# Raw-Bass fused cross-attention and top-2 MoE feed-forward, with float32r hi/lo splits, hand-placed semaphores and phase-shared SBUF

A Trainium2 kernel in raw Bass, reviewed for correctness before it was run.

## The reference

~~~python
import numpy as np
import jax
import jax.numpy as jnp
def _softmax(x, axis=-1):
    return jax.nn.softmax(x, axis=axis)
def _gelu(x):
    return jax.nn.gelu(x, approximate=True)
def _silu(x):
    return jax.nn.silu(x)
def _sigmoid(x):
    return jax.nn.sigmoid(x)
def _layernorm(x, axis=-1, eps=1e-05):
    m = jnp.mean(x, axis=axis, keepdims=True)
    v = jnp.var(x, axis=axis, keepdims=True)
    return (x - m) / jnp.sqrt(v + eps)
def _scatter_add(tgt, idx, src, axis=0):
    return tgt.at[idx].add(src)
def _segment_sum(src, seg, n):
    return jax.ops.segment_sum(src, seg, n)
kernel_name = 'mk_xattn_ffn_d1_seqx_r8_9f8753'
def setup_inputs(seed: int=0):
    np.random.seed(seed)
    _w = jnp.asarray
    def _rec_inputs():
        import jax
        import jax.numpy as jnp
        _rk = jax.random.key(seed)
        x = -0.0003929 + 0.9999 * jax.random.normal(jax.random.fold_in(_rk, 1), (8, 256, 128), jnp.float32)
        _lenS = 256 - jax.random.randint(jax.random.fold_in(_rk, 7), (8,), 0, max(1, 256 // 4) + 1, jnp.int32)
        _lenS2 = 1601 - jax.random.randint(jax.random.fold_in(_rk, 8), (8,), 0, max(1, 1601 // 4) + 1, jnp.int32)
        _ctx_512P = jax.random.normal(jax.random.fold_in(_rk, 11), (8, 16, 64), jnp.float32)
        _ctx_512c = jax.random.dirichlet(jax.random.fold_in(_rk, 511), 0.3 * jnp.ones((16,), jnp.float32), (8, 1601))
        _ctx_512t = jnp.einsum('bsk,bkd->bsd', _ctx_512c, _ctx_512P)
        _ctx_512t = _ctx_512t * jax.lax.rsqrt(jnp.mean(jnp.square(_ctx_512t)) + 1e-12) * 0.953939
        ctx_512 = 4.13588e-05 + 0.999923 * (_ctx_512t + 0.3 * jax.random.normal(jax.random.fold_in(_rk, 611), (8, 1601, 64), jnp.float32))
        return (x, ctx_512)
    x, ctx_512 = _rec_inputs()
    def _L0_xattn_setup():
        import jax, jax.numpy as jnp
        import numpy as np
        B, LQ, LK = (8, 256, 256)
        QD, KD, VD = (128, 64, 64)
        key = jax.random.key(seed)
        ks = jax.random.split(key, 9)
        s = 0.02
        return {'query': jax.random.normal(ks[0], (B, LQ, QD), jnp.float32), 'key': jax.random.normal(ks[1], (B, LK, KD), jnp.float32), 'value': jax.random.normal(ks[2], (B, LK, VD), jnp.float32), 'Wq': jax.random.normal(ks[3], (QD, QD), jnp.float32) * s, 'bq': jnp.zeros((QD,), jnp.float32), 'Wk': jax.random.normal(ks[4], (KD, QD), jnp.float32) * s, 'bk': jnp.zeros((QD,), jnp.float32), 'Wv': jax.random.normal(ks[5], (VD, QD), jnp.float32) * s, 'bv': jnp.zeros((QD,), jnp.float32)}
    _L0_xattn_all = _L0_xattn_setup()
    _L0_xattn_in = {k: v for k, v in _L0_xattn_all.items() if k in ('Wq', 'bq', 'Wk', 'bk', 'Wv', 'bv')}
    del _L0_xattn_all
    def _L0_ffn_setup():
        import jax, jax.numpy as jnp
        import numpy as np
        D, H, O, E, TOPK = (128, 512, 128, 8, 2)
        B, S = (4, 128)
        key = jax.random.key(seed)
        ks = jax.random.split(key, 12)
        std = 0.02
        return {'hidden_states': jax.random.normal(ks[0], (B, S, D), dtype=jnp.float32), 'norm_weight': jnp.ones((D,), dtype=jnp.float32), 'router_w': jax.random.normal(ks[1], (E, D), dtype=jnp.float32) * std, 'sw1': jax.random.normal(ks[2], (D, H), dtype=jnp.float32) * (1.0 / np.sqrt(D)), 'sb1': jnp.zeros((H,), dtype=jnp.float32), 'sw2': jax.random.normal(ks[3], (H, O), dtype=jnp.float32) * (1.0 / np.sqrt(H)), 'sb2': jnp.zeros((O,), dtype=jnp.float32), 'ew1': jax.random.normal(ks[4], (E, D, H), dtype=jnp.float32) * (1.0 / np.sqrt(D)), 'eb1': jnp.zeros((E, H), dtype=jnp.float32), 'ew2': jax.random.normal(ks[5], (E, H, O), dtype=jnp.float32) * (1.0 / np.sqrt(H)), 'eb2': jnp.zeros((E, O), dtype=jnp.float32)}
    _L0_ffn_all = _L0_ffn_setup()
    _L0_ffn_in = {k: v for k, v in _L0_ffn_all.items() if k in ('norm_weight', 'router_w', 'sw1', 'sb1', 'sw2', 'sb2', 'ew1', 'eb1', 'ew2', 'eb2')}
    del _L0_ffn_all
    return {'x': x, 'ctx_512': ctx_512, 'L0_xattn_Wq': _L0_xattn_in['Wq'], 'L0_xattn_bq': _L0_xattn_in['bq'], 'L0_xattn_Wk': _L0_xattn_in['Wk'], 'L0_xattn_bk': _L0_xattn_in['bk'], 'L0_xattn_Wv': _L0_xattn_in['Wv'], 'L0_xattn_bv': _L0_xattn_in['bv'], 'L0_ffn_norm_weight': _L0_ffn_in['norm_weight'], 'L0_ffn_router_w': _L0_ffn_in['router_w'], 'L0_ffn_sw1': _L0_ffn_in['sw1'], 'L0_ffn_sb1': _L0_ffn_in['sb1'], 'L0_ffn_sw2': _L0_ffn_in['sw2'], 'L0_ffn_sb2': _L0_ffn_in['sb2'], 'L0_ffn_ew1': _L0_ffn_in['ew1'], 'L0_ffn_eb1': _L0_ffn_in['eb1'], 'L0_ffn_ew2': _L0_ffn_in['ew2'], 'L0_ffn_eb2': _L0_ffn_in['eb2']}
def reference(x, ctx_512, L0_xattn_Wq, L0_xattn_bq, L0_xattn_Wk, L0_xattn_bk, L0_xattn_Wv, L0_xattn_bv, L0_ffn_norm_weight, L0_ffn_router_w, L0_ffn_sw1, L0_ffn_sb1, L0_ffn_sw2, L0_ffn_sb2, L0_ffn_ew1, L0_ffn_eb1, L0_ffn_ew2, L0_ffn_eb2):
    import jax
    import jax.numpy as jnp
    def _L0_xattn_ref(query, key, value, Wq, bq, Wk, bk, Wv, bv):
        import jax, jax.numpy as jnp
        import numpy as np
        B, LQ, LK = (8, 256, 256)
        QD, KD, VD = (128, 64, 64)
        q = jnp.einsum('bld,de->ble', query, Wq) + bq
        k = jnp.einsum('bld,de->ble', key, Wk) + bk
        v = jnp.einsum('bld,de->ble', value, Wv) + bv
        scores = jnp.einsum('bqe,bke->bqk', q, k)
        attn = jax.nn.softmax(scores, axis=-1)
        out = jnp.einsum('bqk,bke->bqe', attn, v)
        return out
    def _L0_ffn_ref(hidden_states, norm_weight, router_w, sw1, sb1, sw2, sb2, ew1, eb1, ew2, eb2):
        import jax, jax.numpy as jnp
        import numpy as np
        D, H, O, E, TOPK = (128, 512, 128, 8, 2)
        B, S = (4, 128)
        b, s, d = hidden_states.shape
        var = jnp.mean(jnp.square(hidden_states), axis=-1, keepdims=True)
        normed = hidden_states * jax.lax.rsqrt(var + 1e-08) * norm_weight
        shared = jnp.maximum(normed @ sw1 + sb1, 0.0) @ sw2 + sb2
        flat = normed.reshape(-1, d)
        T = flat.shape[0]
        probs = jax.nn.sigmoid(flat @ router_w.T)
        scores, idx = jax.lax.top_k(probs, TOPK)
        w = scores / (jnp.sum(scores, axis=-1, keepdims=True) + 1e-06)
        comb = jnp.zeros((T, E), dtype=flat.dtype)
        comb = comb.at[jnp.arange(T)[:, None], idx].add(w)
        h = jnp.maximum(jnp.einsum('td,edh->teh', flat, ew1) + eb1[None, :, :], 0.0)
        eo = jnp.einsum('teh,eho->teo', h, ew2) + eb2[None, :, :]
        routed = jnp.einsum('teo,te->to', eo, comb)
        return shared + routed.reshape(b, s, -1)
    x = x + _L0_xattn_ref(_layernorm(x, axis=-1), ctx_512, ctx_512, L0_xattn_Wq, L0_xattn_bq, L0_xattn_Wk, L0_xattn_bk, L0_xattn_Wv, L0_xattn_bv)
    x = x + _L0_ffn_ref(_layernorm(x, axis=-1), L0_ffn_norm_weight, L0_ffn_router_w, L0_ffn_sw1, L0_ffn_sb1, L0_ffn_sw2, L0_ffn_sb2, L0_ffn_ew1, L0_ffn_eb1, L0_ffn_ew2, L0_ffn_eb2)
    return x
_drawn_inputs = setup_inputs
def setup_inputs(seed=0):
    import zlib
    import numpy as np
    out = dict(_drawn_inputs(seed))
    spreads = {'L0_xattn_bq': (0.0, 0.278),
     'L0_xattn_bk': (0.0, 0.8),
     'L0_xattn_bv': (0.0, 0.1),
     'L0_ffn_norm_weight': (1.0, 0.2),
     'L0_ffn_sb1': (0.0, 0.1),
     'L0_ffn_sb2': (0.0, 0.1),
     'L0_ffn_eb1': (0.0, 0.1),
     'L0_ffn_eb2': (0.0, 0.1)}
    factors = {}
    for name, (base, spread) in spreads.items():
        noise = np.random.default_rng([zlib.crc32(name.encode()), seed]).standard_normal(out[name].shape)
        drawn = base * np.exp(spread * noise) if base else spread * noise
        out[name] = jnp.asarray(drawn.astype(out[name].dtype))
    for name, factor in factors.items():
        out[name] = (out[name] * factor).astype(out[name].dtype)
    return out
~~~

## The kernel

A first version; none has passed the check yet.

The kernel runs a whole block, layernorm, cross-attention over 1601 context rows, and a routed plus shared feed-forward, as one program with a hand-written stream per engine. Each float32r matmul operand is split into a rounded part and a residual, so two or three fast passes keep close to fp32 accuracy. Batches are software-pipelined in pairs inside `Fori` loops. The buffers of the attention phase are released, and their addresses are used again for the routing and expert phases.

~~~python
from contextlib import ExitStack
import concourse.bass as bass
from concourse import mybir
F32 = mybir.dt.float32
F32R = mybir.dt.float32r
ALU = mybir.AluOpType
ACT = mybir.ActivationFunctionType
AX = mybir.AxisListType.X
P = 128
def wait(eng, sem, value):
    if not (isinstance(value, int) and value <= 0):
        eng.wait_ge(sem, value)
class Chain:
    def __init__(self, eng, sem):
        self.eng, self.sem, self.base, self.n = eng, sem, 0, 0
    def step(self, ins):
        ins.then_inc(self.sem, 1)
        self.n += 1
        self.eng.wait_ge(self.sem, self.base + self.n)
    def enter(self, i, per_round):
        self.first, self.per_round = self.n, per_round
        self.base = (i - 1) * per_round
    def leave(self, rounds):
        assert self.n == self.first + self.per_round, (self.n - self.first, self.per_round)
        self.base, self.n = 0, self.first + rounds * self.per_round
def xattn_moe_kernel(nc, x, ctx, Wq, bq, Wk, bk, Wv, bv, nw, router_w, sw1, sb1, sw2, sb2,
                     ew1, eb1, ew2, eb2, out):
    B, LQ, D = x.shape
    NK, KD = ctx.shape[1:]
    E, _, H = ew1.shape
    T = B * LQ
    NT = T // P
    HB = H // P
    KT = NK // P
    TAIL = NK - KT * P
    TAILE = TAIL + TAIL % 2
    NKT = KT + 1
    NE = E + 1
    CH = 512
    NC = T // CH
    BLK = NE * HB
    PAIRS = B // 2
    assert D == P and LQ == 2 * P and 2 * KD == P and T % CH == 0 and B % 2 == 0
    GROUPS = [(a, min(a + 4, NKT)) for a in range(0, NKT, 4)]
    NG = len(GROUPS)
    def tile_rows(j):
        return P if j < KT else TAIL
    xt = x.rearrange("b (s p) d -> p (b s) d", p=P)
    ot = out.rearrange("b (s p) d -> p (b s) d", p=P)
    comb_d = nc.dram_tensor("comb_scratch", (E, T), F32, kind="Internal").ap()
    with ExitStack() as st:
        def sb(name, shape, dt=F32, ctx_=None):
            return (ctx_ or st).enter_context(nc.sbuf_tensor(name, shape, dt))
        def sem(name):
            return st.enter_context(nc.semaphore(name))
        xa = sb("xa", [P, NT, D])
        xTh = sb("xTh", [P, T], F32R)
        xTl = sb("xTl", [P, T], F32R)
        Wh = sb("Wh", [P, NE, 2 * H], F32R)
        Wl = sb("Wl", [P, NE, 2 * H], F32R)
        ident = sb("ident", [P, P])
        cols = sb("cols", [P, BLK + 4])
        B1, BQ, BK, NW, SB2 = 0, BLK, BLK + 1, BLK + 2, BLK + 3
        eb2s = sb("eb2s", [E, D])
        lgT = sb("lgT", [E, T])
        combT = sb("combT", [E, T])
        rwTh = sb("rwTh", [P, E], F32R)
        rwTl = sb("rwTl", [P, E], F32R)
        ph1 = ExitStack()
        craw = [sb(f"craw{u}", [P, NKT, KD], F32, ph1) for u in range(2)]
        cnat = [sb(f"cnat{u}", [P, NKT, 2 * KD], F32R, ph1) for u in range(2)]
        cT = [sb(f"cT{u}", [P, KT * P + TAILE], F32R, ph1) for u in range(2)]
        probs = [sb(f"probs{s}", [P, NK + NK % 2], F32, ph1) for s in range(2)]
        pTh = sb("pTh", [P, NKT, P], F32R, ph1)
        pTl = sb("pTl", [P, NKT, P], F32R, ph1)
        wraw = [sb(f"wraw{u}", [P, 2 * H], F32, ph1) for u in range(2)]
        xn = sb("xn", [P, 2, D], F32, ph1)
        yn = sb("yn", [P, 2, D], F32, ph1)
        xnT = sb("xnT", [P, LQ], F32, ph1)
        qh = sb("qh", [P, LQ], F32R, ph1)
        ql = sb("ql", [P, LQ], F32R, ph1)
        oT = sb("oT", [P, P], F32, ph1)
        st6 = [sb(f"st6{i}", [P, 2, 6], F32, ph1) for i in range(2)]
        mv1 = [sb(f"mv1{u}", [P, 2, 2], F32, ph1) for u in range(2)]
        mv2 = sb("mv2", [P, 2, 2], F32, ph1)
        lnt = sb("lnt", [P, 8, 2], F32, ph1)
        mhalf = sb("mhalf", [P, 2], F32, ph1)
        eps1 = sb("eps1", [P, 2], F32, ph1)
        eps2 = sb("eps2", [P, 2], F32, ph1)
        zero = sb("zero", [P, 1], F32, ph1)
        mx = sb("mx", [P, 4], F32, ph1)
        nbias = [sb(f"nbias{s}", [P, 1], F32, ph1) for s in range(2)]
        rsum = [sb(f"rsum{s}", [P, 2], F32, ph1) for s in range(2)]
        rinv = sb("rinv", [P, 2], F32, ph1)
        cq = [sb(f"cq{u}", [P, 2], F32, ph1) for u in range(2)]
        rows = sb("rows", [BLK + 4, P], F32, ph1)
        wq_s = sb("wq_s", [P, D], F32, ph1)
        wk_s = sb("wk_s", [KD, D], F32, ph1)
        wv2 = sb("wv2", [P, D], F32, ph1)
        rw_s = sb("rw_s", [E, D], F32, ph1)
        bvB = sb("bvB", [P, D], F32, ph1)
        wqT = sb("wqT", [P, D], F32, ph1)
        wk2T = sb("wk2T", [P, 2 * KD + 1], F32, ph1)
        wqk = sb("wqk", [P, 2 * KD + 1], F32, ph1)
        rwT = sb("rwT", [P, E], F32, ph1)
        bqk = sb("bqk", [P, 2], F32, ph1)
        bqrep = sb("bqrep", [P, P], F32, ph1)
        ph1.close()
        comb = sb("comb", [P, NT, E])
        ph2 = ExitStack()
        lowi = sb("lowi", [P, E, E], F32, ph2)
        pr = sb("pr", [P, NT, E], F32, ph2)
        rk = [sb(f"rk{i}", [P, NT, E, E], F32, ph2) for i in range(2)]
        rank = sb("rank", [P, NT, E], F32, ph2)
        den = sb("den", [P, NT], F32, ph2)
        ph2.close()
        cb = sb("cb", [P, E, T])
        rl = [sb(f"rl{i}", [P, CH]) for i in range(2)]
        hh = [sb(f"hh{j}", [P, CH], F32R) for j in range(HB)]
        hl = [sb(f"hl{j}", [P, CH], F32R) for j in range(HB)]
        acc = sb("acc", [P, CH])
        tmp = [sb(f"tmp{i}", [P, CH]) for i in range(2)]
        fin = sb("fin", [P, CH])
        outs = sb("outs", [P, CH // P, D])
        ps = st.enter_context(nc.psum_tensor("ps", [P, 8, 512], F32))
        S = ps[:, 0:4, :].rearrange("p a b -> p (a b)")
        PT = [ps[:, 4, :], ps[:, 5, :]]
        PV = ps[:, 6, 0:P]
        MI = ps[:, 7, :]
        x_in0, x_in1, setup_in = sem("x_in0"), sem("x_in1"), sem("setup_in")
        ctx_in = [sem("ctx_in0"), sem("ctx_in1")]
        w_in = [sem("w_in0"), sem("w_in1")]
        consts = sem("consts")
        setT, setT_out = sem("setT"), sem("setT_out")
        setM, setM_out = sem("setM"), sem("setM_out")
        c_split = sem("c_split")
        w_split = sem("w_split")
        pool_chain, dve_chain = sem("pool_chain"), sem("dve_chain")
        stats1, stats2 = sem("stats1"), sem("stats2")
        ln1, ln2 = sem("ln1"), sem("ln2")
        cT_full, cT_out = sem("cT_full"), sem("cT_out")
        xnT_full, xnT_out = sem("xnT_full"), sem("xnT_out")
        q_full, qh_out, q_out = sem("q_full"), sem("qh_out"), sem("q_out")
        s_done = sem("s_done")
        bias_done = sem("bias_done")
        exp_done = sem("exp_done")
        pt_full, pth_out, ptl_out = sem("pt_full"), sem("pth_out"), sem("ptl_out")
        pv_done, oT_out = sem("pv_done"), sem("oT_out")
        o_done, x1_out = sem("o_done"), sem("x1_out")
        yT_full, yTh_out, yT_out = sem("yT_full"), sem("yTh_out"), sem("yT_out")
        lg_full = sem("lg_full")
        lgT_full, lgT_out = sem("lgT_full"), sem("lgT_out")
        xb_out, bqk_out = sem("xb_out"), sem("bqk_out")
        nexp, comb_done, combT_full, combT_out = sem("nexp"), sem("comb_done"), sem("combT_full"), sem("combT_out")
        comb_st, cb_in0, cb_in1 = sem("comb_st"), sem("cb_in0"), sem("cb_in1")
        up_done, relu_out, hh_out, split_out = sem("up_done"), sem("relu_out"), sem("hh_out"), sem("split_out")
        down_done = sem("down_done")
        acc_first, tmp_out, acc_out = sem("acc_first"), sem("tmp_out"), sem("acc_out")
        fin_out, finT_full, outs_out, out_st = sem("fin_out"), sem("finT_full"), sem("outs_out"), sem("out_st")
        low_done = sem("low_done")
        block = st.enter_context(nc.Block())
        @block.sync
        def _(sp):
            def load_ctx(b, u):
                nc.sync.dma_start(craw[u][:, 0:KT, :], ctx[b, 0:KT * P, :].rearrange("(p j) d -> p j d", j=KT)).then_inc(ctx_in[u], 16)
                nc.sync.dma_start(craw[u][0:TAIL, KT, :], ctx[b, KT * P:NK, :]).then_inc(ctx_in[u], 16)
            def load_weights(w1, w2, u):
                nc.sync.dma_start(wraw[u][:, 0:H], w1).then_inc(w_in[u], 16)
                nc.sync.dma_start(wraw[u][:, H:2 * H].rearrange("p (j o) -> p j o", j=HB),
                                  w2.rearrange("(j p) o -> p j o", p=P)).then_inc(w_in[u], 16)
            nc.sync.dma_start(xa[:, 0:4, :], xt[:, 0:4, :]).then_inc(x_in0, 16)
            nc.sync.dma_start(wq_s[:], Wq).then_inc(setup_in, 16)
            nc.sync.dma_start(wk_s[:], Wk).then_inc(setup_in, 16)
            nc.sync.dma_start(rows[0:E * HB, :], eb1.rearrange("e (j p) -> (e j) p", p=P)).then_inc(setup_in, 16)
            nc.sync.dma_start(rows[E * HB:BLK, :], sb1.rearrange("(j p) -> j p", p=P)).then_inc(setup_in, 16)
            for r, v in ((BQ, bq), (BK, bk), (NW, nw), (SB2, sb2)):
                nc.sync.dma_start(rows[r:r + 1, :], v.rearrange("(a p) -> a p", a=1)).then_inc(setup_in, 16)
            nc.sync.dma_start(rw_s[:], router_w).then_inc(setup_in, 16)
            nc.sync.dma_start(wv2[0:KD, :], Wv).then_inc(setup_in, 16)
            nc.sync.dma_start(wv2[KD:P, :], Wv).then_inc(setup_in, 16)
            nc.sync.dma_start(bvB[:], bv.partition_broadcast(P)).then_inc(setup_in, 16)
            nc.sync.dma_start(eb2s[:], eb2).then_inc(setup_in, 16)
            sp.wait_ge(consts, 1)
            load_ctx(0, 0)
            load_ctx(1, 1)
            nc.sync.dma_start(xa[:, 4:NT, :], xt[:, 4:NT, :]).then_inc(x_in1, 16)
            load_weights(sw1, sw2, 0)
            load_weights(ew1[0], ew2[0], 1)
            def batch(b, u, last):
                if not last:
                    wait(sp, c_split, b + 1)
                    load_ctx(b + 2, u)
                if not (last and u == 1):
                    wait(sp, w_split, b + 1)
                    load_weights(ew1[b + 1], ew2[b + 1], u)
            batch(0, 0, False)
            batch(1, 1, False)
            with sp.Fori(1, PAIRS - 1) as i:
                batch(2 * i, 0, False)
                batch(2 * i + 1, 1, False)
            batch(B - 2, 0, True)
            batch(B - 1, 1, True)
            sp.wait_ge(combT_out, 1)
            nc.sync.dma_start(comb_d, combT[:]).then_inc(comb_st, 16)
            sp.wait_ge(comb_st, 16)
            sp.wait_ge(w_split, NE)
            nc.sync.dma_start(cb[:, :, 0:CH], comb_d[:, 0:CH].partition_broadcast(P)).then_inc(cb_in0, 16)
            for c in range(1, NC):
                nc.sync.dma_start(cb[:, :, c * CH:(c + 1) * CH],
                                  comb_d[:, c * CH:(c + 1) * CH].partition_broadcast(P)).then_inc(cb_in1, 16)
            with sp.Fori(0, NC) as c:
                sp.wait_ge(outs_out, c + 1)
                nc.sync.dma_start(ot[:, bass.ts(c, CH // P), :], outs[:]).then_inc(out_st, 16)
            sp.wait_ge(out_st, 16 * NC)
        @block.gpsimd
        def _(pool):
            ch = Chain(pool, pool_chain)
            gp = nc.gpsimd
            gp.memset(craw[0][:, KT, :], 0.0)
            gp.memset(craw[1][:, KT, :], 0.0).then_inc(consts, 1)
            ch.step(gp.memset(ident[:], 0.0))
            gp.affine_select(out=ident[:], in_=ident[:], compare_op=ALU.not_equal, fill=1.0, base=0,
                             pattern=[[-1, P]], channel_multiplier=1).then_inc(consts, 1)
            gp.memset(eps1[:], 1e-5)
            gp.memset(eps2[:], 1e-8)
            gp.memset(zero[:], 0.0)
            ch.step(gp.memset(mhalf[:], -0.5))
            def split_ctx(b, k, first=False):
                wait(pool, ctx_in[k], (b + (2 - k)) * 16)
                if not first:
                    wait(pool, pv_done, NG * 2 * (b - 1))
                ch.step(gp.tensor_tensor(cnat[k][:, :, 0:KD], craw[k][:],
                                         zero[:].unsqueeze(2).broadcast_to([P, NKT, KD]), ALU.add))
                gp.tensor_tensor(cnat[k][:, :, KD:2 * KD], craw[k][:], cnat[k][:, :, 0:KD].bitcast(F32),
                                 ALU.subtract).then_inc(c_split, 1)
            def split_weights(e, n, u):
                wait(pool, w_in[u], (n + (2 - u)) * 16)
                ch.step(gp.tensor_tensor(Wh[:, e, :], wraw[u][:], zero[:].broadcast_to([P, 2 * H]), ALU.add))
                gp.tensor_tensor(Wl[:, e, :], wraw[u][:], Wh[:, e, :].bitcast(F32), ALU.subtract).then_inc(w_split, 1)
            def norm1(b, k, first=False):
                pool.wait_ge(stats1, b + 1)
                if not first:
                    pool.wait_ge(xnT_full, b)
                gp.tensor_tensor(lnt[:, 0, :], mv1[k][:, :, 1], eps1[:], ALU.add)
                ch.step(gp.tensor_tensor(xn[:], xa[:, bass.ts(b, 2), :],
                                         mv1[k][:, :, 0].unsqueeze(2).broadcast_to([P, 2, D]), ALU.subtract))
                ch.step(gp.tensor_tensor(lnt[:, 1, :], lnt[:, 0, :], mhalf[:], ALU.pow))
                gp.tensor_tensor(xn[:], xn[:], lnt[:, 1, :].unsqueeze(2).broadcast_to([P, 2, D]),
                                 ALU.mult).then_inc(ln1, 1)
                gp.tensor_tensor(xa[:, bass.ts(b, 2), :], xa[:, bass.ts(b, 2), :],
                                 bvB[:].unsqueeze(1).broadcast_to([P, 2, D]), ALU.add).then_inc(xb_out, 1)
            def norm2(b, k):
                pool.wait_ge(stats2, b + 1)
                if not (isinstance(b, int) and b == 0):
                    pool.wait_ge(yT_full, b)
                gp.tensor_tensor(lnt[:, 2, :], mv2[:, :, 1], eps1[:], ALU.add)
                ch.step(gp.tensor_tensor(yn[:], xa[:, bass.ts(b, 2), :],
                                         mv2[:, :, 0].unsqueeze(2).broadcast_to([P, 2, D]), ALU.subtract))
                ch.step(gp.tensor_tensor(lnt[:, 3, :], lnt[:, 2, :], mhalf[:], ALU.pow))
                ch.step(gp.tensor_tensor(lnt[:, 4, :], mv2[:, :, 1], lnt[:, 3, :], ALU.mult))
                ch.step(gp.tensor_tensor(lnt[:, 5, :], lnt[:, 4, :], lnt[:, 3, :], ALU.mult))
                ch.step(gp.tensor_tensor(lnt[:, 6, :], lnt[:, 5, :], eps2[:], ALU.add))
                ch.step(gp.tensor_tensor(lnt[:, 7, :], lnt[:, 6, :], mhalf[:], ALU.pow))
                ch.step(gp.tensor_tensor(lnt[:, 0, :], lnt[:, 7, :], lnt[:, 3, :], ALU.mult))
                gp.tensor_tensor(yn[:], yn[:], lnt[:, 0, :].unsqueeze(2).broadcast_to([P, 2, D]),
                                 ALU.mult).then_inc(ln2, 1)
            split_ctx(0, 0, first=True)
            pool.wait_ge(setup_in, 16 * 13)
            norm1(0, 0, first=True)
            def batch(b, k, last=False):
                if not last:
                    split_ctx(b + 1, 1 - k, first=isinstance(b, int) and b == 0)
                    norm1(b + 1, 1 - k)
                if not (isinstance(b, int) and b == 0):
                    norm2(b - 1, 1 - k)
                if isinstance(b, int) and b == 0:
                    split_weights(E, 0, 0)
                split_weights(b, b + 1, 1 - k)
            batch(0, 0)
            batch(1, 1)
            with pool.Fori(1, PAIRS - 1) as i:
                ch.enter(i, 2 * (1 + 2 + 7 + 1))
                batch(2 * i, 0)
                batch(2 * i + 1, 1)
            ch.leave(PAIRS - 2)
            batch(B - 2, 0)
            batch(B - 1, 1, last=True)
            norm2(B - 1, 1)
            pool.wait_ge(yT_full, B)
            ch.step(gp.memset(lowi[:], 1.0))
            gp.affine_select(out=lowi[:], in_=lowi[:], compare_op=ALU.is_gt, fill=0.0, base=0,
                             pattern=[[1, E], [-1, E]], channel_multiplier=0).then_inc(low_done, 1)
            def sums(c):
                for e in range(1, E):
                    pool.wait_ge(tmp_out, (E - 1) * c + e)
                    if e == 1:
                        pool.wait_ge(acc_first, c + 1)
                    gp.tensor_tensor(acc[:], acc[:], tmp[e % 2][:], ALU.add).then_inc(acc_out, 1)
                    pool.wait_ge(acc_out, (E - 1) * c + e)
            with pool.Fori(0, NC) as c:
                sums(c)
        @block.scalar
        def _(act):
            a = nc.scalar
            act.wait_ge(setT, 4)
            a.copy(wqT[:], ps[:, 0, 0:D]).then_inc(setT_out, 1)
            a.copy(cols[:], ps[:, 2, 0:BLK + 4]).then_inc(setT_out, 1)
            a.copy(rwT[:], ps[:, 3, 0:E]).then_inc(setT_out, 1)
            act.wait_ge(setM, 3)
            a.copy(wqk[:], ps[:, 0, 0:2 * KD + 1]).then_inc(setM_out, 1)
            def ctx_groups(b, k):
                for g, (j0, j1) in enumerate(GROUPS):
                    act.wait_ge(cT_full, NG * b + g + 1)
                    w = (j1 - j0) * P if j1 <= KT else TAILE
                    a.copy(cT[k][:, j0 * P:j0 * P + w], PT[g % 2][:, 0:w]).then_inc(cT_out, 1)
            def queries(b):
                act.wait_ge(xnT_full, b + 1)
                a.copy(xnT[:], MI[:, 0:LQ]).then_inc(xnT_out, 1)
                act.wait_ge(q_full, b + 1)
                a.activation(qh[:], MI[:, 0:LQ], ACT.Identity, bias=bqk[:, 0:1]).then_inc(qh_out, 1)
            def exps(g, s):
                act.wait_ge(bias_done, g + 1)
                a.activation(probs[s][:, 0:1024], S[:, 0:1024], ACT.Exp, bias=nbias[s][:],
                             accum_out=rsum[s][:, 0:1]).then_inc(exp_done, 1)
                a.activation(probs[s][:, 1024:NK], S[:, 1024:NK], ACT.Exp, bias=nbias[s][:],
                             accum_out=rsum[s][:, 1:2]).then_inc(exp_done, 1)
            def prob_groups(g):
                for n, (j0, j1) in enumerate(GROUPS):
                    act.wait_ge(pt_full, NG * g + n + 1)
                    r = tile_rows(j1 - 1)
                    a.copy(pTh[0:r, j0:j1, :].rearrange("p a b -> p (a b)"),
                           PT[n % 2][0:r, 0:(j1 - j0) * P]).then_inc(pth_out, 1)
            def attn_out(g):
                act.wait_ge(pv_done, NG * (g + 1))
                a.copy(oT[:], PV).then_inc(oT_out, 1)
            def normedT(b):
                act.wait_ge(yT_full, b + 1)
                a.activation(xTh[:, bass.ts(b, LQ)], MI[:, 0:LQ], ACT.Copy, scale=cols[:, NW:NW + 1]).then_inc(yTh_out, 1)
            ctx_groups(0, 0)
            act.wait_ge(bqk_out, 1)
            queries(0)
            def batch(b, k, last=False):
                for s in range(2):
                    g = 2 * b + s
                    exps(g, s)
                    prob_groups(g)
                    attn_out(g)
                    if s == 0 and not last:
                        ctx_groups(b + 1, 1 - k)
                        queries(b + 1)
                    if s == 1 and not (isinstance(b, int) and b == 0):
                        normedT(b - 1)
            batch(0, 0)
            batch(1, 1)
            with act.Fori(1, PAIRS - 1) as i:
                batch(2 * i, 0)
                batch(2 * i + 1, 1)
            batch(B - 2, 0)
            batch(B - 1, 1, last=True)
            normedT(B - 1)
            act.wait_ge(lg_full, 1)
            a.activation(pr[:].rearrange("p t e -> p (t e)"), MI[:, 0:NT * E], ACT.Exp, scale=-1.0).then_inc(nexp, 1)
            act.wait_ge(combT_full, 1)
            a.copy(combT[:], S[0:E, 0:T]).then_inc(combT_out, 1)
            def relus(c):
                for m in range(BLK):
                    j = m % HB
                    act.wait_ge(up_done, BLK * c + m + 1)
                    wait(act, split_out, BLK * c + m - 1)
                    a.activation(rl[m % 2][:], ps[:, j, :], ACT.Relu, bias=cols[:, B1 + m:B1 + m + 1]).then_inc(relu_out, 1)
            relus(0)
            with act.Fori(1, NC) as c:
                relus(c)
        @block.tensor
        def _(pe):
            mm, tr = nc.tensor.matmul, nc.tensor.transpose
            pe.wait_ge(consts, 2)
            pe.wait_ge(setup_in, 16 * 13)
            tr(ps[:, 0, 0:D], wq_s[:], ident[:]).then_inc(setT, 1)
            tr(ps[:, 1, 0:KD], wk_s[:], ident[0:KD, 0:KD]).then_inc(setT, 1)
            tr(ps[:, 2, 0:BLK + 4], rows[:], ident[0:BLK + 4, 0:BLK + 4]).then_inc(setT, 1)
            tr(ps[:, 3, 0:E], rw_s[:], ident[0:E, 0:E]).then_inc(setT, 1)
            pe.wait_ge(setT_out, 6)
            mm(ps[:, 0, 0:2 * KD + 1], wqT[:], wk2T[:], start=True, stop=True).then_inc(setM, 1)
            mm(ps[:, 1, 0:1], wk2T[:, 0:2 * KD], cols[:, BQ:BQ + 1], start=True, stop=True).then_inc(setM, 1)
            mm(ps[:, 2, 0:1], bqrep[:], cols[:, BK:BK + 1], start=True, stop=True).then_inc(setM, 1)
            def ctx_groups(b, k):
                pe.wait_ge(c_split, b + 1)
                for g, (j0, j1) in enumerate(GROUPS):
                    if g < 2:
                        wait(pe, ptl_out, NG * (2 * b - 1) - 1 + g)
                    else:
                        pe.wait_ge(cT_out, NG * b + g - 1)
                    for j in range(j0, j1):
                        r = P if j < KT else TAILE
                        last = tr(PT[g % 2][:, (j - j0) * P:(j - j0) * P + r],
                                  cnat[k][0:r, j, :].bitcast(F32), ident[0:r, 0:r])
                    last.then_inc(cT_full, 1)
            def queries(b):
                pe.wait_ge(ln1, b + 1)
                wait(pe, x1_out, 2 * b - 1)
                for s in range(2):
                    last = tr(MI[:, s * P:(s + 1) * P], xn[:, s, :], ident[:])
                last.then_inc(xnT_full, 1)
                pe.wait_ge(xnT_out, b + 1)
                mm(MI[:, 0:LQ], wqk[:, 0:2 * KD], xnT[:], start=True, stop=True)
                for s in range(2):
                    last = mm(MI[:, LQ + s:LQ + s + 1], xnT[:, s * P:(s + 1) * P], wqk[:, 2 * KD:2 * KD + 1],
                              start=True, stop=True)
                last.then_inc(q_full, 1)
            def scores(g, b, k, s):
                if s == 0:
                    pe.wait_ge(cT_out, NG * (b + 1))
                    pe.wait_ge(q_out, b + 1)
                for half in range(2):
                    wait(pe, exp_done, 2 * g - 1 + half)
                    for a0 in range(1024 * half, min(1024 * half + 1024, KT * P + TAILE), 512):
                        w = min(512, KT * P + TAILE - a0)
                        mm(S[:, a0:a0 + w], qh[:, s * P:(s + 1) * P], cT[k][:, a0:a0 + w], start=True, stop=False)
                        last = mm(S[:, a0:a0 + w], ql[:, s * P:(s + 1) * P], cT[k][:, a0:a0 + w], start=False, stop=True)
                    last.then_inc(s_done, 1)
            def attend(g, k, s, after_ctx):
                def turn(n):
                    j0, j1 = GROUPS[n]
                    if n >= 2 or not after_ctx:
                        pe.wait_ge(ptl_out, NG * g + n - 1)
                    for j in range(j0, j1):
                        r = tile_rows(j)
                        last = tr(PT[n % 2][0:r, (j - j0) * P:(j - j0 + 1) * P],
                                  probs[s][:, j * P:j * P + r], ident[:])
                    last.then_inc(pt_full, 1)
                def product(n):
                    j0, j1 = GROUPS[n]
                    pe.wait_ge(ptl_out, NG * g + n + 1)
                    if n == 0:
                        wait(pe, oT_out, g)
                    for j in range(j0, j1):
                        r = tile_rows(j)
                        mm(PV, cnat[k][0:r, j, :], pTh[0:r, j, :], start=(j == 0), stop=False)
                        last = mm(PV, cnat[k][0:r, j, :], pTl[0:r, j, :], start=False, stop=(j == NKT - 1))
                    last.then_inc(pv_done, 1)
                pe.wait_ge(exp_done, 2 * g + 2)
                turn(0)
                turn(1)
                for n in range(NG):
                    product(n)
                    if n + 2 < NG:
                        turn(n + 2)
            def project(g, b, s):
                pe.wait_ge(oT_out, g + 1)
                wait(pe, x1_out, g)
                if s == 0:
                    wait(pe, lgT_out, b - 1)
                mm(MI[:, 0:D], oT[:], wv2[:], start=True, stop=True).then_inc(o_done, 1)
            def normedT(b, g):
                pe.wait_ge(ln2, b + 1)
                pe.wait_ge(x1_out, g + 1)
                for s in range(2):
                    last = tr(MI[:, s * P:(s + 1) * P], yn[:, s, :], ident[:])
                last.then_inc(yT_full, 1)
            def router(b):
                pe.wait_ge(yT_out, b + 1)
                t = bass.ts(b, LQ)
                mm(MI[0:E, 0:LQ], rwTh[:], xTh[:, t], start=True, stop=False)
                mm(MI[0:E, 0:LQ], rwTh[:], xTl[:, t], start=False, stop=False)
                mm(MI[0:E, 0:LQ], rwTl[:], xTh[:, t], start=False, stop=True).then_inc(lgT_full, 1)
            ctx_groups(0, 0)
            pe.wait_ge(setM_out, 1)
            pe.wait_ge(bqk_out, 1)
            queries(0)
            scores(0, 0, 0, 0)
            def batch(b, k, last=False):
                scores(2 * b + 1, b, k, 1)
                attend(2 * b, k, 0, after_ctx=isinstance(b, int) and b == 0)
                project(2 * b, b, 0)
                if not last:
                    ctx_groups(b + 1, 1 - k)
                    queries(b + 1)
                    scores(2 * b + 2, b + 1, 1 - k, 0)
                attend(2 * b + 1, k, 1, after_ctx=not last)
                project(2 * b + 1, b, 1)
                if not (isinstance(b, int) and b == 0):
                    normedT(b - 1, 2 * b + 1)
                    router(b - 1)
            batch(0, 0)
            batch(1, 1)
            with pe.Fori(1, PAIRS - 1) as i:
                batch(2 * i, 0)
                batch(2 * i + 1, 1)
            batch(B - 2, 0)
            batch(B - 1, 1, last=True)
            pe.wait_ge(lgT_out, B - 1)
            normedT(B - 1, 2 * B - 1)
            router(B - 1)
            pe.wait_ge(lgT_out, B)
            for t in range(NT):
                last = tr(MI[:, t * E:(t + 1) * E], lgT[:, t * P:(t + 1) * P], ident[0:E, 0:E])
            last.then_inc(lg_full, 1)
            pe.wait_ge(comb_done, 1)
            for t in range(NT):
                last = tr(S[0:E, t * P:(t + 1) * P], comb[:, t, :], ident[:])
            last.then_inc(combT_full, 1)
            pe.wait_ge(combT_out, 1)
            LAG = 3
            def up(c, m):
                e, j = m // HB, m % HB
                wait(pe, relu_out, BLK * c + m - 3)
                w = slice(j * P, (j + 1) * P)
                xs = bass.ts(c, CH)
                mm(ps[:, j, :], Wh[:, e, w], xTh[:, xs], start=True, stop=False)
                mm(ps[:, j, :], Wh[:, e, w], xTl[:, xs], start=False, stop=False)
                mm(ps[:, j, :], Wl[:, e, w], xTh[:, xs], start=False, stop=True).then_inc(up_done, 1)
            def down(c, m):
                e, j = m // HB, m % HB
                y = ps[:, 4 + e % 3, :]
                first = j == 0
                if first and e == 3:
                    pe.wait_ge(acc_first, c + 1)
                elif first and e > 3:
                    pe.wait_ge(tmp_out, (E - 1) * c + e - 3)
                elif first and e == E % 3:
                    wait(pe, fin_out, c)
                elif first:
                    wait(pe, tmp_out, (E - 1) * (c - 1) + e + 6)
                if first and e == E:
                    xs = bass.ts(c, CH)
                    mm(y, eb2s[:], combT[:, xs], start=True, stop=False)
                    first = False
                pe.wait_ge(split_out, BLK * c + m + 1)
                w = slice(H + j * P, H + (j + 1) * P)
                mm(y, Wh[:, e, w], hh[j][:], start=first, stop=False)
                mm(y, Wl[:, e, w], hh[j][:], start=False, stop=False)
                last = mm(y, Wh[:, e, w], hl[j][:], start=False, stop=(j == HB - 1))
                last.then_inc(down_done, 1)
            def out_transposes(c):
                pe.wait_ge(fin_out, c + 1)
                wait(pe, outs_out, c)
                for t in range(CH // P):
                    last = tr(MI[:, t * P:(t + 1) * P], fin[:, t * P:(t + 1) * P], ident[:])
                last.then_inc(finT_full, 1)
            def chunk(c):
                for m in range(BLK):
                    up(c, m)
                    if m >= LAG:
                        down(c, m - LAG)
                    elif not (isinstance(c, int) and c == 0):
                        down(c - 1, BLK + m - LAG)
                    if m == 8 and not (isinstance(c, int) and c == 0):
                        out_transposes(c - 1)
            pe.wait_ge(nexp, 1)
            pe.wait_ge(w_split, NE)
            chunk(0)
            with pe.Fori(1, NC) as c:
                chunk(c)
            for m in range(BLK - LAG, BLK):
                down(NC - 1, m)
            out_transposes(NC - 1)
        @block.vector
        def _(dve):
            v = nc.vector
            ch = Chain(dve, dve_chain)
            def stats(b, of):
                for s in range(2):
                    last = v.bn_stats(st6[of][:, s, :], xa[:, 2 * b + s, :])
                return last
            def moments(dst, of, done):
                for s in range(2):
                    last = v.bn_aggr(dst[:, s, :], st6[of][:, s, :])
                last.then_inc(done, 1)
            dve.wait_ge(x_in0, 16)
            for b in range(2):
                ch.step(stats(b, 0))
                moments(mv1[b], 0, stats1)
                dve.wait_ge(stats1, b + 1)
            dve.wait_ge(setT, 4)
            v.tensor_copy(wk2T[:, 0:KD], ps[:, 1, 0:KD])
            v.tensor_copy(wk2T[:, KD:2 * KD], ps[:, 1, 0:KD]).then_inc(setT_out, 1)
            dve.wait_ge(setT_out, 4)
            v.tensor_copy(wk2T[:, 2 * KD:2 * KD + 1], cols[:, BK:BK + 1]).then_inc(setT_out, 1)
            v.tensor_copy(bqrep[:], cols[:, BQ:BQ + 1].broadcast_to([P, P])).then_inc(setT_out, 1)
            ch.step(v.tensor_copy(rwTh[:], rwT[:]))
            ch.step(v.tensor_tensor(rwTl[:], rwT[:], rwTh[:].bitcast(F32), ALU.subtract))
            dve.wait_ge(setM, 3)
            v.tensor_copy(bqk[:, 0:1], ps[:, 1, 0:1])
            v.tensor_copy(bqk[:, 1:2], ps[:, 2, 0:1]).then_inc(bqk_out, 1)
            dve.wait_ge(bqk_out, 1)
            def queries(b, k):
                dve.wait_ge(qh_out, b + 1)
                v.scalar_tensor_tensor(out=ql[:], in0=MI[:, 0:LQ], scalar=bqk[:, 0:1], in1=qh[:].bitcast(F32),
                                       op0=ALU.add, op1=ALU.subtract)
                v.tensor_scalar(cq[k][:], MI[:, LQ:LQ + 2], bqk[:, 1:2], None, ALU.add).then_inc(q_out, 1)
            def row_max(g, k, s):
                dve.wait_ge(s_done, 2 * g + 1)
                v.tensor_reduce(mx[:, 0:1], S[:, 0:1024], AX, ALU.max)
                dve.wait_ge(s_done, 2 * g + 2)
                ch.step(v.tensor_reduce(mx[:, 1:2], S[:, 1024:NK], AX, ALU.max))
                ch.step(v.scalar_tensor_tensor(out=mx[:, 2:3], in0=mx[:, 0:1], scalar=mx[:, 1:2],
                                               in1=cq[k][:, s:s + 1], op0=ALU.max, op1=ALU.add))
                v.scalar_tensor_tensor(out=nbias[s][:], in0=mx[:, 2:3], scalar=-1.0, in1=cq[k][:, s:s + 1],
                                       op0=ALU.mult, op1=ALU.add).then_inc(bias_done, 1)
            def prob_groups(g):
                for n, (j0, j1) in enumerate(GROUPS):
                    dve.wait_ge(pth_out, NG * g + n + 1)
                    r = tile_rows(j1 - 1)
                    v.tensor_tensor(pTl[0:r, j0:j1, :].rearrange("p a b -> p (a b)"), PT[n % 2][0:r, 0:(j1 - j0) * P],
                                    pTh[0:r, j0:j1, :].rearrange("p a b -> p (a b)").bitcast(F32),
                                    ALU.subtract).then_inc(ptl_out, 1)
            def x1(g, b, s):
                dve.wait_ge(exp_done, 2 * g + 2)
                ch.step(v.tensor_tensor(rinv[:, 0:1], rsum[s][:, 0:1], rsum[s][:, 1:2], ALU.add))
                ch.step(v.reciprocal(rinv[:, 1:2], rinv[:, 0:1]))
                wait(dve, xb_out, b + 1)
                dve.wait_ge(o_done, g + 1)
                v.scalar_tensor_tensor(out=xa[:, g, :], in0=MI[:, 0:D], scalar=rinv[:, 1:2], in1=xa[:, g, :],
                                       op0=ALU.mult, op1=ALU.add).then_inc(x1_out, 1)
            def normedT(b):
                dve.wait_ge(yTh_out, b + 1)
                t = bass.ts(b, LQ)
                v.scalar_tensor_tensor(out=xTl[:, t], in0=MI[:, 0:LQ], scalar=cols[:, NW:NW + 1],
                                       in1=xTh[:, t].bitcast(F32), op0=ALU.mult, op1=ALU.subtract).then_inc(yT_out, 1)
            def router(b):
                dve.wait_ge(lgT_full, b + 1)
                v.tensor_copy(lgT[:, bass.ts(b, LQ)], MI[0:E, 0:LQ]).then_inc(lgT_out, 1)
            dve.wait_ge(x_in1, 16)
            queries(0, 0)
            row_max(0, 0, 0)
            def batch(b, k, last=False):
                later = not (isinstance(b, int) and b == 0)
                ahead = not last and not (isinstance(b, int) and b == B - 2)
                if later:
                    wait(dve, ln2, b - 1)
                row_max(2 * b + 1, k, 1)
                if later:
                    stats(b - 1, 1)
                prob_groups(2 * b)
                x1(2 * b, b, 0)
                if later:
                    moments(mv2, 1, stats2)
                if not last:
                    queries(b + 1, 1 - k)
                    row_max(2 * b + 2, 1 - k, 0)
                if ahead:
                    stats(b + 2, 0)
                prob_groups(2 * b + 1)
                x1(2 * b + 1, b, 1)
                if ahead:
                    moments(mv1[k], 0, stats1)
                if later:
                    normedT(b - 1)
                    router(b - 1)
            batch(0, 0)
            batch(1, 1)
            with dve.Fori(1, PAIRS - 1) as i:
                ch.enter(i, 2 * (4 + 4))
                batch(2 * i, 0)
                batch(2 * i + 1, 1)
            ch.leave(PAIRS - 2)
            batch(B - 2, 0)
            batch(B - 1, 1, last=True)
            dve.wait_ge(x1_out, 2 * B)
            dve.wait_ge(ln2, B - 1)
            ch.step(stats(B - 1, 1))
            moments(mv2, 1, stats2)
            normedT(B - 1)
            router(B - 1)
            dve.wait_ge(nexp, 1)
            ch.step(v.tensor_scalar(pr[:], pr[:], 1.0, None, ALU.add))
            ch.step(v.reciprocal(pr[:], pr[:]))
            mine = pr[:].unsqueeze(3).broadcast_to([P, NT, E, E])
            other = pr[:].unsqueeze(2).broadcast_to([P, NT, E, E])
            ch.step(v.tensor_tensor(rk[0][:], other, mine, ALU.is_equal))
            dve.wait_ge(low_done, 1)
            ch.step(v.tensor_tensor(rk[0][:], rk[0][:], lowi[:].unsqueeze(1).broadcast_to([P, NT, E, E]), ALU.mult))
            ch.step(v.tensor_tensor(rk[1][:], other, mine, ALU.is_gt))
            ch.step(v.tensor_tensor(rk[1][:], rk[1][:], rk[0][:], ALU.add))
            ch.step(v.tensor_reduce(rank[:], rk[1][:], AX, ALU.add))
            ch.step(v.scalar_tensor_tensor(out=comb[:], in0=rank[:], scalar=1.5, in1=pr[:], op0=ALU.is_lt, op1=ALU.mult))
            ch.step(v.tensor_reduce(den[:], comb[:], AX, ALU.add))
            ch.step(v.tensor_scalar(den[:], den[:], 1e-6, None, ALU.add))
            ch.step(v.reciprocal(den[:], den[:]))
            v.tensor_tensor(comb[:], comb[:], den[:].unsqueeze(2).broadcast_to([P, NT, E]), ALU.mult).then_inc(comb_done, 1)
            def split(c, m):
                j = m % HB
                dve.wait_ge(relu_out, BLK * c + m + 1)
                wait(dve, down_done, BLK * c + m - 3)
                v.tensor_copy(hh[j][:], rl[m % 2][:]).then_inc(hh_out, 1)
                dve.wait_ge(hh_out, BLK * c + m + 1)
                v.tensor_tensor(hl[j][:], rl[m % 2][:], hh[j][:].bitcast(F32), ALU.subtract).then_inc(split_out, 1)
            def weigh(c, e):
                dve.wait_ge(down_done, BLK * c + HB * (e + 1))
                y, w = ps[:, 4 + e % 3, :], cb[:, e, bass.ts(c, CH)]
                if e == 0:
                    v.tensor_tensor(acc[:], y, w, ALU.mult).then_inc(acc_first, 1)
                    dve.wait_ge(acc_first, c + 1)
                else:
                    wait(dve, acc_out, (E - 1) * c + e - 2)
                    v.tensor_tensor(tmp[e % 2][:], y, w, ALU.mult).then_inc(tmp_out, 1)
            def finish(c):
                dve.wait_ge(down_done, BLK * (c + 1))
                dve.wait_ge(acc_out, (E - 1) * (c + 1))
                wait(dve, finT_full, c)
                v.scalar_tensor_tensor(out=fin[:], in0=ps[:, 4 + E % 3, :], scalar=cols[:, SB2:SB2 + 1], in1=acc[:],
                                       op0=ALU.add, op1=ALU.add).then_inc(fin_out, 1)
            def store(c):
                dve.wait_ge(finT_full, c + 1)
                wait(dve, out_st, 16 * c)
                v.tensor_tensor(outs[:], MI[:].rearrange("p (t d) -> p t d", d=D),
                                xa[:, bass.ts(c, CH // P), :], ALU.add).then_inc(outs_out, 1)
            def chunk(c):
                later = not (isinstance(c, int) and c == 0)
                for m in range(BLK):
                    split(c, m)
                    if m == 3 and later:
                        finish(c - 1)
                    if m == 9 and later:
                        store(c - 1)
                    if m % HB == 3 and m > 3:
                        weigh(c, m // HB - 1)
            dve.wait_ge(cb_in0, 16)
            chunk(0)
            dve.wait_ge(cb_in1, 16 * (NC - 1))
            with dve.Fori(1, NC) as c:
                chunk(c)
            finish(NC - 1)
            store(NC - 1)
_INS = ['x', 'ctx_512', 'L0_xattn_Wq', 'L0_xattn_bq', 'L0_xattn_Wk', 'L0_xattn_bk', 'L0_xattn_Wv', 'L0_xattn_bv',
        'L0_ffn_norm_weight', 'L0_ffn_router_w', 'L0_ffn_sw1', 'L0_ffn_sb1', 'L0_ffn_sw2', 'L0_ffn_sb2',
        'L0_ffn_ew1', 'L0_ffn_eb1', 'L0_ffn_ew2', 'L0_ffn_eb2']
_OUTS = [((8, 256, 128), 'float32')]
def kernel(**inputs):
    import numpy as _np
    import concourse.bacc as _bacc
    from concourse import mybir as _mybir
    from concourse.bass_utils import run_bass_kernel_spmd as _run
    nc = _bacc.Bacc("TRN2", target_bir_lowering=False, num_devices=1)
    arrays, args = {}, []
    for name in _INS:
        a = _np.ascontiguousarray(inputs[name])
        arrays[f"in_{name}_dram"] = a
        args.append(nc.dram_tensor(f"in_{name}_dram", a.shape, _mybir.dt.from_np(a.dtype), kind="ExternalInput").ap())
    for i, (shape, dtype) in enumerate(_OUTS):
        dt = _mybir.dt.from_np(_np.dtype(dtype))
        args.append(nc.dram_tensor(f"out_{i}_dram", shape, dt, kind="ExternalOutput").ap())
    xattn_moe_kernel(nc, *args)
    r = _run(nc, [arrays], core_ids=[0])
    got = tuple(r.results[0][f"out_{i}_dram"] for i in range(len(_OUTS)))
    return got[0]
~~~

## The check

The check is the build for the chip, then a run in the instruction-level simulator with its race detector on. The run must end, and the outputs must be finite and agree with the reference within bounds. The ways it can end:

A. it passes
B. a data race: two accesses to the same memory (SBUF, PSUM or DRAM) that nothing orders, a PSUM bank conflict among them
C. a semaphore race: a wait that different increments can meet, or an increment or clear that is not ordered with a wait and can change what the wait sees
D. deadlock or hang: instructions wait on each other for ever, whether the build finds the cycle, the simulator stops, or the run times out
E. NaN or inf turns up in an output or on the way
F. wrong values: finite, but they differ from the reference by more than the check allows
G. a read of memory that was never written or still holds another tile's data, or an access out of bounds
H. the build refuses the kernel: no space, an operand or instruction that the hardware rules do not allow, or a check of the builder such as low-precision accumulation
I. the chip stops the program with an error

## The review, before the run

Constants: B=8, NK=1601, KT=12, TAIL=65, TAILE=66, NG=4, BLK=36, NC=4.

**SBUF budget (least trusted).**
- The persistent tensors take 115,936 bytes per partition.
- The last phase (`comb`, `cb` 65,536, `rl`, `hh`, `hl`, `acc`, `tmp`, `fin`, `outs`) takes 96,768. The total is 212,704.
- The Trainium skill's SBUF page gives about 208 KiB usable, about 212,800, so about 100 bytes remain.
- Constants or coarser padding could use that up. With 32-byte padding it fits.
- The attention phase peaks near 194.5 KB.

**Reuse of phase addresses.**
- `cb` covers `craw` through part of `wraw[1]`. SP waits `combT_out`, `comb_st` and `w_split, NE`, so PE, DVE, ACT and pool are finished there.
- `rl` and `hh` cover `xn`, `yn`, `qh`, `lnt` and `zero`. Their writers follow `up_done`, which follows PE's waits on `w_split, NE` and on the last `ln2`.
- `pr`, `rk` and `lowi` lie over `craw` and `cnat[0]`, behind `lg_full` or, for `lowi`, pool's own later `ch.step` waits.

**DMA counts.**
- `setup_in` has 13 transfers and the waits ask 16*13.
- `ctx_in[k]` gets 32 per load; `(b + (2 - k)) * 16` gives 32, 64 and so on.
- `w_in[0]` ends at five loads, 160, matching n=8.
- No pair is reissued before `c_split` or `w_split`.

**Chains.**
- Pool takes 1+2+7+1=11 steps per batch and DVE 4+4=8. Both match `per_round`.
- Each same-engine read-after-write in the batches of pool and DVE has a step, or a later step, in between.

**PSUM banks 0–3.**
- `scores` waits `exp_done, 2*g-1+half`, so each half is rewritten only after its own exp. The halves lie in different banks.
- Setup leftovers are closed by `setM_out` and `bqk_out`.

**Banks 4–5.**
- `ctx_groups` waits `NG*(2*b-1)-1+g`, which is turn 2 or 3 of the previous attend.
- With `after_ctx`, `turn` skips its wait, but `scores` with s=0 has already waited for all of `cT_out`.

**Banks 6 and 7.**
- PV waits `oT_out, g`.
- MI passes from queries (`q_out`) to project (`x1_out`), normedT, router (`lgT_out, b-1`) and the next project. Each hand-over has a wait.
- ACT and DVE read it one after the other.

**Attention buffers.**
- `cnat` waits `pv_done, NG*2*(b-1)`.
- `xn` waits `xnT_full`, `yn` waits `yT_full`, and `mv2` waits `ln2, b-1`.
- `mv1` is protected by `xb_out` in `x1`.

**Expert pipeline.**
- Up bank: `relu_out` m-3. `rl`: `split_out` m-1. `hh`/`hl`: `down_done` m-3. All three are exact.
- For the y banks at distance three, e=3 uses `acc_first`, e>3 uses `tmp_out` 7c+e-3, e=2 uses `fin_out`, and e=0,1 use 7(c-1)+e+6.
- For `tmp[1]` at e=1 of a later chunk, `acc_out` 7c-1 is one short of the needed 7c. `finish(c-1)` at m=3 already waited for 7c, and `weigh(c,1)` comes at m=11.
- `acc`, `fin`, `outs` and MI are closed by `acc_out`, `finT_full`, `out_st` and `outs_out`.

**Deadlock.** Walking batches 0 and 1, a loop trip and the tail, every wait names work issued earlier in its producer's stream. At m=3 of a chunk, `finish` needs the down of block 35, which PE issues at m=2.

**Uninitialised reads.**
- Rows 65 and up of `craw[:, KT]` are zeroed, so the 66-row tail transpose reads zeros.
- `probs` column 1601 is never read.
- Tail products use 65 rows on both operands.

**Accumulation bits.** Per the Trainium skill's PSUM page, a first matmul clears the bits of its whole bank on the 32-partition quadrants it writes. No other group starts in a bank while PV, a y bank or an up bank is open. The single-column matmuls in MI follow a finished group.

**Mathematics.**
- The key permutation is the same in `cT`, `probs` and `cnat`.
- `cq` cancels in the softmax bias.
- `bv` is added once, since softmax weights sum to one.
- Rank ties favour the lower index, as top_k does.
- `eb2` enters through `combT` and `sb2` through `cols`.

**Left open.** `ALU.pow` on the GpSimd engine and float32r operands at K=65 depend on the builder accepting them.

Chances: A 0.61, B 0.07, C 0.03, D 0.04, E 0.02, F 0.07, G 0.02, H 0.13, I 0.01.

Forecast: A.

## The result

The version passed the check.

## Why

The pass fits the waits and in-order steps traced below. No run with a part left out is shown, so every slip named below is not run.

**Space.** The persistent tensors take 115,936 bytes per partition and the last phase 96,768. The sum is 212,704, under 208 KiB = 212,992. All these sizes are multiples of 32. One more `[P, 128]` fp32 tensor (512 bytes) would exceed that figure. The builder's own limit is not printed, so only the fact that the kernel fits is known.

**Reused addresses.** `cb` starts 512 bytes into the released area, behind `comb`, and runs into `wraw[1]`; `rl[0]` takes the last bytes of `wraw[1]` (1,056 if `cT` and `probs` are laid out without padding). SP waits `sp.wait_ge(combT_out, 1)`, `comb_st` and `sp.wait_ge(w_split, NE)` before it fills `cb`. PE waits `pe.wait_ge(w_split, NE)` before the first `up`, and ACT writes `rl` only after `up_done`. The last weight split also stands ahead of `norm2(B - 1, 1)` in pool's stream, whose `ln2` leads on to `combT_out`; the waits on `w_split` state the order directly instead of through pool finishing in order.

**A semaphore with two writers.** `setT_out` is raised three times by ACT and three times by DVE. DVE's `dve.wait_ge(setT_out, 4)` comes after only one of its own increments, so 4 needs all three of ACT's. A wait for 3 could pass with `rwT` still unwritten.

**MI, bank 7.** One bank serves queries, projection, normed transpose and router. Within the batches, the order of PE's writes is closed by `wait(pe, x1_out, 2 * b - 1)` and `xnT_out` in `queries`, `q_out` in `scores`, `wait(pe, x1_out, g)` in `project`, `pe.wait_ge(x1_out, g + 1)` in `normedT`, `yT_out` in `router` and `wait(pe, lgT_out, b - 1)`. The router of batch b-2 raises `lgT_out` to b-1, so the last count is exact.

**PT, banks 4 and 5.** Context loading for batch b+1 waits for `ptl_out` 8b+3+g, which is turn 2 or 3 of attend 2b. When `turn` skips its wait, `scores` has already waited for all of `cT_out`.

**Same-engine hand-over.** `x1(1)` writes `xa[:, 1, :]`, and `stats(0, 1)` in batch 1 reads it with no wait on `x1_out`. `row_max(3, ...)` stands between them with two `ch.step` calls, each waiting for a later DVE instruction. This relies on DVE finishing in order, and the detector accepted it.

**Chain counts in loops.** Pool makes 11 steps per batch and DVE 8, equal to half of each `per_round`; `leave` asserts it. The bases therefore advance correctly over the two trips.

**Experts.** A y bank returns after three experts, and each branch in `down` waits for its last reader. For `tmp[1]`, `wait(dve, acc_out, (E - 1) * c + e - 2)` asks 7c-1 where 7c is needed. `finish(c - 1)` at m == 3 has already waited for 7c, and `weigh(c, 1)` runs at m == 11. The wait in `weigh` alone would not cover this place.

**Numbers.** The router and expert products use hi·hi, hi·lo and lo·hi and leave out the lo·lo product. In attention, `cnat` holds high and low halves side by side. The doubled columns of `wk2T` and doubled rows of `wv2` add both back.

The result does not tell how close the values came to the bounds.

## On a chip

No chip run is shown. The Trainium skill's page "ScalarE: Activation LUTs" measures `exp` off by up to 165 ULP on trn2, and `pr`, which feeds the top-2 choice through `rank` and 1.5, is built from that function, so a near tie could fall differently from the reference. Nothing shown tells how the chip's GpSimd rounds into float32r or evaluates `ALU.pow`.

## The review in hindsight

The forecast was right. What decided it was working the doubtful places to a number. The space count left about 100 bytes rather than an overrun, and the one wait that looked short (`acc_out` 7c-1) was closed by `finish(c-1)` at m=3 ahead of `weigh(c,1)` at m=11. The review stopped there only after finding the line that supplies the missing count.

Three places got less work than they deserved. `setT_out` takes increments from both ACT and DVE, which is the shape a semaphore race has, and its waits of 4 and 6 were never counted; they hold. The same-engine rule was stated in general ("a step, or a later step, in between") without working the least obvious case, `x1(1)` followed by `stats(0, 1)`, which has no wait on `x1_out`. The mathematics list says nothing of the hi/lo split, although the chance for wrong values depends in part on which product terms are kept.

The points it left open, `ALU.pow` on GpSimd and float32r operands of 65 rows, were closed by the build accepting them.

## What to carry to other kernels

When a semaphore wait looks one count short, search the waiting engine's own earlier instructions for a stronger wait on the same semaphore before calling it a fault. When buffers of a finished phase are released and reallocated, lay out the byte offsets of both phases and name, for each overlap, the wait that retires the last old reader and writer. When two engines raise one semaphore, check each wait against the largest count reachable with one of the needed increments still missing.
